# A change to a kernel

A Trainium2 kernel in raw Bass. Each change is traced through the code before it is run; then its result is given, and at the end why.

## The inputs

The reference program's inputs, by name, type and shape:

~~~text
x: float32 [50000, 256]
src: int32 [25000]
dst: int32 [25000]
edge_attr_20: float32 [25000, 20]
L0_gnn_Wf1: float32 [20, 256]
L0_gnn_bf1: float32 [256]
L0_gnn_Wf2: float32 [256, 256]
L0_gnn_bf2: float32 [256]
L0_gnn_Wu1: float32 [256, 256]
L0_gnn_bu1: float32 [256]
L0_gnn_Wu2: float32 [256, 256]
L0_gnn_bu2: float32 [256]
L0_gnn_gamma: float32 [256]
L0_gnn_beta: float32 [256]
L1_gnn_theta_w: float32 [256, 256]
L1_gnn_theta_b: float32 [256]
L1_gnn_phi_w: float32 [256, 256]
L1_gnn_phi_b: float32 [256]
~~~

## The kernel

This version passes the check below. Parts that the changes do not touch are left out, as marked.

~~~python
from contextlib import ExitStack
import concourse.bass as bass
from concourse import mybir
F32 = mybir.dt.float32
BF16 = mybir.dt.bfloat16
I32 = mybir.dt.int32
U32 = mybir.dt.uint32
ALU = mybir.AluOpType
ACT = mybir.ActivationFunctionType
P = 128
SUB = 4
TE = SUB * P
LO = 256
ROUND = 1.5 * 2.0 ** 31
SKIP = 65536.0
EPS = 1e-5
class Tile:
    def __init__(self, c, unroll=1, k=None):
        self.c, self.unroll, self.k = c, unroll, k
        self.n = c if k is None else k * unroll + c
    def slot(self, m):
        return self.c % m
    def turn(self, m):
        return self.c // m if self.k is None else self.k * (self.unroll // m) + self.c // m
def pipeline(eng, count, unroll, stages):
    lags = max(lag for lag, _ in stages)
    def step(c, k=None):
        for lag, body in stages:
            if k is not None or 0 <= c - lag < count:
                body(Tile(c - lag, unroll, k))
    first = lags + max(unroll, 2)
    rounds = (count - first) // unroll
    for c in range(first):
        step(c)
    with eng.Fori(0, rounds) as k:
        for j in range(unroll):
            step(first + j, k)
    for c in range(first + rounds * unroll, count + lags):
        step(c)
def wait(eng, sem, value, most=None):
    if isinstance(value, int):
        if most is not None:
            value = min(value, most)
        if value <= 0:
            return
    eng.wait_ge(sem, value)
def build(nc, x, src, dst, attr, wf1, bf1, wf2, bf2, wu1, bu1, wu2, bu2, gamma, beta,
          theta_w, theta_b, phi_w, phi_b, out):
    N, D = x.shape
    E, G = attr.shape
    KC = D // P
    NT = -(-E // TE)
    COLS = NT * SUB
    EP = NT * TE
    PAD_KEY = N + 47
    assert N <= PAD_KEY < LO * LO and KC == 2 and D == LO
    W0 = 24
    OTHER0, KEY0 = G, G + 2
    W1 = 4
    OTHER1, KEY1 = 0, 2
    R = 5
    SLOTS = 4
    NN = N // (P * R)
    TAIL = N - NN * P * R
    ZR = 2 * R
    NZ = N // (P * ZR)
    assert TAIL <= P and N - NZ * P * ZR == TAIL
    ctx = ExitStack()
    with ctx:
        def sb(name, shape, dt=F32):
            return ctx.enter_context(nc.sbuf_tensor(name, shape, dt))
        def ps(name, shape, dt=F32):
            return ctx.enter_context(nc.psum_tensor(name, shape, dt))
        def sem(name):
            return ctx.enter_context(nc.semaphore(name))
        sorted0 = nc.dram_tensor("sorted0", (EP + 1, W0), F32).ap()
        sorted1 = nc.dram_tensor("sorted1", (EP + 1, W1), F32).ap()
        d_tab = nc.dram_tensor("d_tab", (N, D), F32).ap()
        x1_tab = nc.dram_tensor("x1_tab", (N, D), F32).ap()
# ... lines 80 to 84 left out
        before = sb("before", [P, P])
# ... lines 86 to 102 left out
        bn_scale = sb("bn_scale", [P, D])
        bn_shift = sb("bn_shift", [P, D])
# ... lines 105 to 142 left out
        same = sb("same", [P, 2, TE])
        attr_t = sb("attr_t", [G, TE])
        gathered = sb("gathered", [P, 2, SUB, D])
        h1_xt = sb("h1_xt", [P, 4 * KC * TE])
        h1 = h1_xt[:, 0:2 * KC * TE].rearrange("p (s c e) -> p s c e", s=2, c=KC)
        xt = h1_xt[:, 2 * KC * TE:4 * KC * TE].rearrange("p (s c e) -> p s c e", s=2, c=KC)
        xt2 = h1
        attr_s = h1_xt[:, 0:COLS * G].rearrange("p (t g) -> p t g", g=G)
        msg = sb("msg", [P, KC, TE])
        agg = sb("agg", [P, 2, KC, TE])
        zt = sb("zt", [P, 2, KC, TE])
        d_rows = sb("d_rows", [P, 2, SUB, D])
        sq = sb("sq", [P, 2, SUB, D])
        acc_d = sb("acc_d", [P, SUB, D])
        acc_q = sb("acc_q", [P, SUB, D])
        node_x_all = sb("node_x_all", [P, SLOTS * R * D])
        node_d_all = sb("node_d_all", [P, SLOTS * R * D])
        node_x = node_x_all[:, :].rearrange("p (s r d) -> p s r d", s=SLOTS, r=R)
        node_d = node_d_all[:, :].rearrange("p (s r d) -> p s r d", s=SLOTS, r=R)
        pay0 = node_x_all[:, 0:COLS * W0].rearrange("p (t w) -> p t w", w=W0)
        gathered2 = node_d_all[:, 0:4 * SUB * D].rearrange("p (s g d) -> p s g d", s=4, g=SUB)
        stats = sb("stats", [P, SLOTS, R, 6])
        moment = sb("moment", [P, SLOTS, 5, R])
        spread = sb("spread", [P, SLOTS, 2, R])
        sd = sb("sd", [P, SLOTS, 2, R])
        inv = sb("inv", [P, SLOTS, 2, R])
        neg = sb("neg", [P, SLOTS, 2, R])
        bank = [ps(f"bank{i}", [P, TE]) for i in range(8)]
        s_pad = sem("padding_set")
        s_const = sem("constants_made")
# ... lines 173 to 177 left out
        s_fill = sem("d_tab_filled")
# ... lines 179 to 187 left out
        def sort_sems(a):
            return {k: sem(f"{k}{a}") for k in (
                "split", "parts_c", "hot_c", "counted", "prefix", "offset", "base_in", "parts_s", "hot_s",
                "high_bank", "high_ready", "ready", "tab_hi_ready", "tab_ready", "added", "looked_up",
                "place_found", "place_ready", "pay_ready")} | {
                    "scattered": [sem(f"scattered{a}_{i}") for i in range(2)]}
        sort_s = [sort_sems(0), sort_sems(1)]
        def layer_sems(a, names):
            return {k: sem(f"{k}{a}") for k in names} | {
                "edges_in": [sem(f"edges_in{a}_{i}") for i in range(4)],
                "gathered": [sem(f"gathered{a}_{i}") for i in range(2)],
                "scattered": [sem(f"rows_scattered{a}_{i}") for i in range(2)]}
        l0 = layer_sems(0, ("key_bank", "key_row", "attr_bank", "attr_t", "h1_bank", "h1", "xt_bank", "xt",
                            "filt_bank", "msg", "same", "agg", "z_bank", "z", "h_bank", "d", "sq", "stats",
                            "tails", "tail_step", "ends"))
        l1 = layer_sems(1, ("key_bank", "key_row", "xt_bank", "xt", "xt2_bank", "xt2", "e_bank", "e", "same",
                            "best", "best_bank", "sum", "stats", "mv", "spread", "sd", "inv", "neg", "rows",
                            "tails", "tail_step", "ends"))
        s_sum = sem("column_sums")
        s_bn = sem("batch_norm_step")
        s_bn_sd = sem("batch_norm_sd")
        s_bn_v = sem("batch_norm_variance")
        nd = {k: sem(f"node_{k}") for k in ("step", "stats", "mv", "spread", "sd", "inv", "neg", "rows")}
        nd_in = [sem(f"node_in_{i}") for i in range(SLOTS)]
        nd_out = [sem(f"node_out_{i}") for i in range(SLOTS)]
        s_pad_row = sem("pad_rows_written")
        s_order = sem("order_step")
        s_order_pe = sem("inversions_summed")
        s_in_order = sem("edges_stored_in_order")
        s_placed1 = sem("sorted1_complete")
        sorted_rows = [t[0:EP, :].rearrange("(t s p) w -> t p s w", s=SUB, p=P) for t in (sorted0, sorted1)]
        next_rows = [t[1:EP + 1, :].rearrange("(t s p) w -> t p s w", s=SUB, p=P) for t in (sorted0, sorted1)]
        def node_tiles(t):
            return t[0:NN * P * R, :].rearrange("(t p r) d -> t p r d", p=P, r=R)
        WT = [W0, W1]
        KEY = [KEY0, KEY1]
        OTHER = [OTHER0, OTHER1]
        FULL = E // COLS
        REST = E - FULL * COLS
        def halves(a):
            return part_i[:, a, :].rearrange("p (t s) -> p t s", s=SUB)
        block = ctx.enter_context(nc.Block())
        @block.sync
        def _(sp):
# ... lines 232 to 251 left out
            for j, b in enumerate((bu2, gamma, beta)):
                sp.dma_start(rows_b[:, j, :],
                             b.rearrange("(a d) -> a d", a=1).to_broadcast([P, D])).then_inc(s_w_in, 16)
            sp.wait_ge(s_const, 8)
            sp.dma_start(sorted0[EP:EP + 1, :], pad_row[:, :]).then_inc(s_pad_row, 16)
# ... lines 257 to 263 left out
            with sp.Fori(0, NZ) as t:
                sp.dma_start(zero_tiles[t], node_d_all[:, 0:ZR * D]).then_inc(s_fill, 16)
            sp.dma_start(d_tab[NZ * P * ZR:N, :], node_d_all[0:TAIL, 0:D]).then_inc(s_fill, 16)
            def load_edges(a, ly):
                def body(t):
# ... lines 269 to 280 left out
                                 allow_slow_non_contiguous=True).then_inc(ly["edges_in"][s], 16)
                return body
            pipeline(sp, NT, 4, [(0, load_edges(0, l0))])
            def load_nodes(t):
                s = t.slot(SLOTS)
                wait(sp, nd_out[s], t.turn(SLOTS) * 32)
                sp.dma_start(node_x[:, s, :, :], node_tiles(x)[t.n]).then_inc(nd_in[s], 16)
                sp.dma_start(node_d[:, s, :, :], node_tiles(d_tab)[t.n]).then_inc(nd_in[s], 16)
            sp.wait_ge(s_fill, 16 * (NZ + 1))
            for i in range(2):
                sp.wait_ge(l0["scattered"][i], 16 * SUB * ((NT + 1 - i) // 2))
            pipeline(sp, NN, SLOTS, [(0, load_nodes)])
            s = NN % SLOTS
            sp.wait_ge(nd_out[s], (NN // SLOTS) * 32)
            sp.dma_start(node_x[0:TAIL, s, 0, :], x[NN * P * R:N, :]).then_inc(nd_in[s], 16)
            sp.dma_start(node_d[0:TAIL, s, 0, :], d_tab[NN * P * R:N, :]).then_inc(nd_in[s], 16)
            sp.wait_ge(s_placed1, 1)
            pipeline(sp, NT, 4, [(0, load_edges(1, l1))])
        @block.gpsimd
        def _(pool):
# ... lines 301 to 313 left out
            def scatter_payload(a, so, table):
                def body(t):
                    s = t.slot(2)
                    pool.wait_ge(so["pay_ready"], t.n + 1)
                    pool.wait_ge(so["place_ready"], t.n + 1)
                    pool.nop(nofuse=True)
                    for g in range(SUB):
                        pool.indirect_dma_start(
                            out=table, out_offset=bass.IndirectOffsetOnAxis(
                                ap=place_i[:, s, g:g + 1].bitcast(U32), axis=0),
                            in_=pay_t[:, s, g, 0:WT[a]], in_offset=None).then_inc(so["scattered"][s], 16)
                return body
            def gather(idx, table, to, done):
                for g in range(SUB):
                    pool.indirect_dma_start(
                        out=to[:, g, :], out_offset=None, in_=table,
                        in_offset=bass.IndirectOffsetOnAxis(ap=idx[g], axis=0)).then_inc(done, 16)
            def scatter_tails(table, ready, rows, sems):
                def body(t):
                    s = t.slot(2)
                    pool.wait_ge(ready[0], ready[1] * (t.n + 1))
                    pool.nop(nofuse=True)
                    for g in range(SUB):
                        pool.indirect_dma_start(
                            out=table, out_offset=bass.IndirectOffsetOnAxis(
                                ap=tail_i[:, t.slot(4), g:g + 1].bitcast(U32), axis=0),
                            in_=rows[:, s, g, :], in_offset=None, bounds_check=N - 1,
                            oob_is_err=False).then_inc(sems[s], 16)
                return body
            pipeline(pool, NT, 2, [(0, scatter_payload(0, sort_s[0], sorted0))])
            def gather0(t):
                s = t.slot(2)
                wait(pool, l0["xt_bank"], 2 * (t.n - 1))
                pool.wait_ge(l0["ends"], t.n + 1)
                pool.nop(nofuse=True)
                gather([ends_i[:, t.slot(4), 0, g:g + 1].bitcast(U32) for g in range(SUB)], x,
                       gathered[:, s], l0["gathered"][s])
            pool.wait_ge(s_fill, 16 * (NZ + 1))
            pipeline(pool, NT, 4, [(0, gather0), (3, scatter_tails(d_tab, (l0["d"], 2), d_rows, l0["scattered"]))])
            pool.wait_ge(s_in_order, 16)
# ... lines 354 to 358 left out
            def gather1(t):
                s = t.slot(2)
                wait(pool, l1["xt_bank"], 2 * (t.n - 1))
                wait(pool, l1["sum"], 2 * (t.n - 3))
                pool.wait_ge(l1["ends"], t.n + 1)
                pool.nop(nofuse=True)
                q = t.slot(4)
                gather([ends_i[:, q, 0, g:g + 1].bitcast(U32) for g in range(SUB)], x1_tab,
                       gathered[:, s], l1["gathered"][s])
                gather([ends_i[:, q, 1, g:g + 1].bitcast(U32) for g in range(SUB)], x1_tab,
                       gathered2[:, q], l1["gathered"][s])
            for s in range(SLOTS):
                pool.wait_ge(nd_out[s], 32 * ((NN + 1 + SLOTS - 1 - s) // SLOTS))
            pipeline(pool, NT, 4, [(0, gather1), (3, scatter_tails(out, (l1["rows"], 1), sq, l1["scattered"]))])
            for i in range(2):
# ... lines 374 to 378 left out
        def _(pe):
            def sort(a, so):
                pe.matmul(tab_bank[:, :], zeros_b[:, 0:P], zeros_b[:, :], start=True, stop=False, skip_group_check=True)
                def add_counts(s, last_sem):
                    for g in range(SUB):
                        for c in range(2):
                            mm = pe.matmul(tab_bank[:, c * LO:(c + 1) * LO], hot_hi[:, s, g, c * P:(c + 1) * P],
                                           hot_lo[:, s, g, :], start=False, stop=(g == SUB - 1 and c == 1),
                                           skip_group_check=True)
                    mm.then_inc(last_sem, 1)
                def count(t):
                    pe.wait_ge(so["hot_c"], t.n + 1)
                    add_counts(t.slot(2), so["counted"])
                pipeline(pe, NT, 2, [(0, count)])
                pe.wait_ge(so["prefix"], 4)
                pe.matmul(off_bank[:, 0:2], before[:, :], tot[:, :], start=True, stop=False, skip_group_check=True)
                pe.matmul(off_bank[:, 1:2], ones[:, 0:P], tot[:, 0:1], start=False, stop=True,
                          skip_group_check=True).then_inc(so["offset"], 1)
                pe.wait_ge(so["prefix"], 7)
                pe.matmul(tab_bank[:, 0:LO], ident[:, :], base[:, 0, :], start=True, stop=False, skip_group_check=True)
                pe.matmul(tab_bank[:, LO:2 * LO], ident[:, :], base[:, 1, :], start=False, stop=False,
                          skip_group_check=True).then_inc(so["base_in"], 1)
                def high_rows(t):
                    wait(pe, so["high_ready"], t.n - 1)
                    for g in range(SUB):
                        mm = pe.transpose(high_bank[t.slot(2)][:, g * P:(g + 1) * P],
                                          high_b[:, bass.ds(t.n * SUB + g, 1)].to_broadcast([P, P]), ident_b[:, :])
                    mm.then_inc(so["high_bank"], 1)
                def look_up(t):
                    s = t.slot(2)
                    pe.wait_ge(so["tab_ready"], t.n + 1)
                    pe.wait_ge(so["hot_s"], t.n + 1)
                    add_counts(s, so["added"])
                    pe.wait_ge(so["ready"], t.n + 1)
                    wait(pe, so["place_found"], t.n - 1)
                    for g in range(SUB):
                        to = bank[4 + 2 * s + g // 2][:, (g % 2) * LO:(g % 2 + 1) * LO]
                        for c in range(2):
                            hot = hot_hi_t[:, s, c, g * P:(g + 1) * P]
                            pe.matmul(to, hot, tab_hi[:, s, c * LO:(c + 1) * LO], start=(c == 0), stop=False)
                            pe.matmul(to, hot, tab_lo[:, s, c * LO:(c + 1) * LO], start=False, stop=False)
                        for e in range(g + 1):
                            mm = pe.matmul(to, earlier[:, s, e, g * P:(g + 1) * P], hot_lo[:, s, e, :],
                                           start=False, stop=(e == g))
                    mm.then_inc(so["looked_up"], 1)
                pipeline(pe, NT, 2, [(0, high_rows), (1, look_up)])
# ... lines 425 to 445 left out
            L = l0
            def keys_attrs(t):
                wait(pe, L["msg"], 2 * (t.n - 1))
                wait(pe, L["key_row"], t.n)
                pe.wait_ge(L["edges_in"][t.slot(4)], 32 * t.turn(4) + 32)
                for g in range(SUB):
                    mm = pe.transpose(bank[4][:, g * P:(g + 1) * P],
                                      edge[:, t.slot(4), g, KEY0:KEY0 + 1].to_broadcast([P, P]), ident[:, :])
                mm.then_inc(L["key_bank"], 1)
                wait(pe, L["attr_t"], t.n)
                for g in range(SUB):
                    mm = pe.transpose(bank[5][0:G, g * P:(g + 1) * P], edge[:, t.slot(4), g, 0:G], ident[:, :])
                mm.then_inc(L["attr_bank"], 1)
            def update_in(t):
                s = t.slot(2)
                pe.wait_ge(L["agg"], 2 * (t.n + 1))
                for o in range(KC):
                    wait(pe, L["z"], 2 * (t.n - 1) + o + 1)
# ... lines 464 to 486 left out
            def filter_in(t):
                pe.wait_ge(L["attr_t"], t.n + 1)
                for o in range(KC):
                    if o == 0:
                        wait(pe, L["h1"], 2 * (t.n - 1) + 1)
                    else:
                        wait(pe, L["z"], 2 * (t.n - 2) + 1)
                    pe.matmul(bank[6 if o == 0 else 0][:, :], wf1_s[:, o * P:(o + 1) * P], attr_t[:, :],
                              start=True, stop=True).then_inc(L["h1_bank"], 1)
# ... lines 496 to 528 left out
            M = l1
# ... lines 530 to 550 left out
            def edge_mlp(t):
                s = t.slot(2)
                pe.wait_ge(M["xt"], 2 * (t.n + 1))
                pe.wait_ge(M["xt2"], 2 * (t.n + 1))
                for o in range(KC):
                    wait(pe, M["e"], 2 * (t.n - 1) + o + 1)
                    for c in range(KC):
                        pe.matmul(bank[5 + o][:, :], w_dst[:, c, o * P:(o + 1) * P], xt2[:, s, c, :],
                                  start=(c == 0), stop=False)
                        mm = pe.matmul(bank[5 + o][:, :], w_src[:, c, o * P:(o + 1) * P], xt[:, s, c, :],
                                       start=False, stop=(c == KC - 1))
                    mm.then_inc(M["e_bank"], 1)
# ... lines 563 to 576 left out
        def _(act):
# ... lines 578 to 588 left out
            def sort(a, so, pay):
                def high_copy(t):
                    s = t.slot(2)
                    act.wait_ge(so["high_bank"], t.n + 1)
                    wait(act, so["ready"], t.n - 1)
                    act.copy(high_row[:, s, :], high_bank[s]).then_inc(so["high_ready"], 1)
                def lay_out(t):
                    s = t.slot(2)
                    wait(act, so["scattered"][s], 64 * t.turn(2))
                    act.copy(pay_t[:, s, :, 0:WT[a]],
                             pay[:, bass.ds(t.n * SUB, SUB), :]).then_inc(so["pay_ready"], 1)
                pipeline(act, NT, 2, [(0, high_copy), (1, lay_out)])
# ... lines 601 to 604 left out
            L = l0
            def keys_attrs(t):
                s = t.slot(2)
                wait(act, L["same"], t.n - 1)
                if not (t.k is None and t.c == 0):
                    act.wait_ge(L["key_row"], t.n)
                    act.copy(key_row[:, s, 0:1], key_row[:, 1 - s, TE:TE + 1])
                act.wait_ge(L["key_bank"], t.n + 1)
                act.copy(key_row[:, s, 1:TE + 1], bank[4][:, :]).then_inc(L["key_row"], 1)
                act.wait_ge(L["attr_bank"], t.n + 1)
                act.copy(attr_t[:, :], bank[5][0:G, :]).then_inc(L["attr_t"], 1)
            def silu_z(t):
                s = t.slot(2)
                wait(act, L["h_bank"], 2 * (t.n - 1))
                for o in range(KC):
                    act.wait_ge(L["z_bank"], 2 * t.n + o + 1)
                    act.activation(zt[:, s, o, :], bank[o][:, :], ACT.Silu, bias=cols[:, 2, o:o + 1]).then_inc(L["z"], 1)
            def squares(t):
                s = t.slot(2)
                wait(act, L["stats"], t.n - 1)
                for g in range(SUB):
                    if g % 2 == 0:
                        act.wait_ge(L["d"], 2 * t.n + g // 2 + 1)
                    act.activation(sq[:, s, g, :], d_rows[:, s, g, :], ACT.Square,
                                   scale=is_last[:, t.slot(4), g:g + 1]).then_inc(L["sq"], 1)
            def silu_h1(t):
                s = t.slot(2)
                wait(act, L["filt_bank"], 2 * (t.n - 1))
                for o in range(KC):
                    act.wait_ge(L["h1_bank"], 2 * t.n + o + 1)
                    act.activation(h1[:, s, o, :], bank[6 if o == 0 else 0][:, :], ACT.Silu,
                                   bias=cols[:, 0, o:o + 1]).then_inc(L["h1"], 1)
            def copy_xt(t):
                s = t.slot(2)
                wait(act, L["msg"], 2 * (t.n - 1))
                for c in range(KC):
                    act.wait_ge(L["xt_bank"], 2 * t.n + c + 1)
                    act.copy(xt[:, s, c, :], bank[1 + c][:, :]).then_inc(L["xt"], 1)
# ... lines 643 to 645 left out
            def roots(t, rows=P, r=R):
                s = t.slot(SLOTS)
                act.wait_ge(nd["spread"], t.n + 1)
                act.activation(sd[0:rows, s, :, 0:r], spread[0:rows, s, :, 0:r], ACT.Sqrt).then_inc(nd["sd"], 1)
            def norm_rows(t, rows=P, r=R):
                s = t.slot(SLOTS)
                act.wait_ge(nd["neg"], t.n + 1)
                for j in range(r):
                    act.activation(node_x[0:rows, s, j, :], node_d[0:rows, s, j, :], ACT.Identity,
                                   scale=inv[0:rows, s, 1, j:j + 1], bias=neg[0:rows, s, 1, j:j + 1])
                for j in range(r):
                    mm = act.activation(node_d[0:rows, s, j, :], node_d[0:rows, s, j, :], ACT.Identity,
                                        scale=inv[0:rows, s, 0, j:j + 1], bias=neg[0:rows, s, 0, j:j + 1])
                mm.then_inc(nd["rows"], 1)
            def store_nodes(t):
                s = t.slot(SLOTS)
                act.wait_ge(nd["rows"], t.n + 1)
                act.dma_start(node_tiles(x1_tab)[t.n], node_d[:, s, :, :]).then_inc(nd_out[s], 16)
                act.dma_start(node_tiles(out)[t.n], node_x[:, s, :, :]).then_inc(nd_out[s], 16)
            pipeline(act, NN, SLOTS, [(0, roots), (1, norm_rows), (2, store_nodes)])
            roots(Tile(NN), TAIL, 1)
            norm_rows(Tile(NN), TAIL, 1)
            s = NN % SLOTS
            act.wait_ge(nd["rows"], NN + 1)
            act.dma_start(x1_tab[NN * P * R:N, :], node_d[0:TAIL, s, 0, :]).then_inc(nd_out[s], 16)
            act.dma_start(out[NN * P * R:N, :], node_x[0:TAIL, s, 0, :]).then_inc(nd_out[s], 16)
            with act.If(act.value_load(out_of_order_i[0:1, 0:1]) > 0):
                sort(1, sort_s[1], pay1)
            M = l1
            def best_norm(t):
                s = t.slot(2)
                act.wait_ge(M["spread"], t.n + 1)
                act.activation(sd[:, s, 0, 0:SUB], spread[:, s, 0, 0:SUB], ACT.Sqrt).then_inc(M["sd"], 1)
                act.wait_ge(M["neg"], t.n + 1)
                wait(act, M["scattered"][s], 64 * t.turn(2))
                for g in range(SUB):
                    mm = act.activation(sq[:, s, g, :], d_rows[:, s, g, :], ACT.Identity,
                                        scale=inv[:, s, 0, g:g + 1], bias=neg[:, s, 0, g:g + 1])
                mm.then_inc(M["rows"], 1)
            def copies(t):
# ... lines 686 to 697 left out
                act.wait_ge(M["key_bank"], t.n + 1)
                act.copy(key_row[:, s, 1:TE + 1], bank[7][:, :]).then_inc(M["key_row"], 1)
            def relu_e(t):
                s = t.slot(2)
                wait(act, M["best"], 2 * (t.n - 1))
                for o in range(KC):
                    act.wait_ge(M["e_bank"], 2 * t.n + o + 1)
                    act.activation(zt[:, s, o, :], bank[5 + o][:, :], ACT.Relu, bias=cols[:, 5, o:o + 1]).then_inc(M["e"], 1)
            pipeline(act, NT, 4, [(0, copies), (2, best_norm), (1, relu_e)])
        @block.vector
        def _(dve):
# ... lines 709 to 711 left out
            dve.memset(other_i[:, :, :], 0).then_inc(s_pad, 1)
            dve.memset(node_d_all[:, 0:ZR * D], 0.0).then_inc(s_zero, 1)
            dve.memset(zeros_b[:, :], 0.0).then_inc(s_const_v, 1)
            dve.memset(acc_d[:, :, :], 0.0)
# ... lines 716 to 726 left out
            def split(a, so):
                dve.tensor_scalar(part_i[:, 0, :], key_i[:, a, :], 8, None, ALU.logical_shift_right)
                dve.tensor_scalar(part_i[:, 1, :], key_i[:, a, :], LO - 1, None, ALU.bitwise_and).then_inc(so["split"], 1)
                dve.wait_ge(so["split"], 1)
                dve.tensor_copy(part_f[:, :, 0, :], halves(0))
                dve.tensor_copy(high_b[:, :], part_i[:, 0, :])
                dve.tensor_copy(part_f[:, :, 1, :], halves(1)).then_inc(so["split"], 1)
                dve.wait_ge(so["split"], 2)
            def one_hots(t, so, parts_sem, hot_sem):
                s = t.slot(2)
                dve.tensor_copy(parts[:, s, :, :], part_f[:, bass.ds(t.n, 1), :, :].rearrange(
                    "p a c s -> p (a c) s")).then_inc(so[parts_sem], 1)
                dve.wait_ge(so[parts_sem], t.n + 1)
                for g in range(SUB):
                    dve.tensor_scalar(hot_hi[:, s, g, :], iota_b[:, :], parts[:, s, 0, g:g + 1], None, ALU.is_equal)
                    mm = dve.tensor_scalar(hot_lo[:, s, g, :], iota_b[:, :], parts[:, s, 1, g:g + 1], None, ALU.is_equal)
                mm.then_inc(so[hot_sem], 1)
            def sort(a, so):
                def count(t):
                    wait(dve, so["counted"], t.n - 1)
                    one_hots(t, so, "parts_c", "hot_c")
                pipeline(dve, NT, 2, [(0, count)])
                dve.wait_ge(so["counted"], NT)
                dve.tensor_copy(cnt_s[:, :, :], tab_bank[:, :].rearrange("p (c k) -> p c k", c=2)).then_inc(so["prefix"], 1)
                dve.wait_ge(so["prefix"], 1)
                for c in range(2):
                    mm = dve.tensor_tensor_scan(incl[:, c, :], ones[:, :], cnt_s[:, c, :], 0.0, ALU.mult, ALU.add)
                mm.then_inc(so["prefix"], 1)
                dve.wait_ge(so["prefix"], 2)
                dve.tensor_tensor(base[:, :, :], incl[:, :, :], cnt_s[:, :, :], ALU.subtract).then_inc(so["prefix"], 1)
                dve.tensor_copy(tot[:, :], incl[:, :, LO - 1]).then_inc(so["prefix"], 1)
                dve.wait_ge(so["offset"], 1)
                dve.tensor_copy(off[:, :], off_bank[:, 0:2]).then_inc(so["prefix"], 1)
                dve.wait_ge(so["prefix"], 5)
                for c in range(2):
                    dve.tensor_scalar(base[:, c, :], base[:, c, :], off[:, c:c + 1], None, ALU.add).then_inc(so["prefix"], 1)
                def prepare(t):
                    s = t.slot(2)
                    wait(dve, so["looked_up"], t.n - 1)
                    one_hots(t, so, "parts_s", "hot_s")
                    dve.wait_ge(so["high_ready"], t.n + 1)
                    for c in range(2):
                        dve.tensor_scalar(hot_hi_t[:, s, c, :], high_row[:, s, :], row_id[:, c:c + 1], None, ALU.is_equal)
                    for e in range(SUB):
                        mm = dve.scalar_tensor_tensor(
                            out=earlier[:, s, e, e * P:(e + 1) * P], in0=high_row[:, s, e * P:(e + 1) * P],
                            scalar=parts[:, s, 0, e:e + 1], in1=before_b[:, :], op0=ALU.is_equal, op1=ALU.mult)
                        if e < SUB - 1:
                            mm = dve.tensor_scalar(earlier[:, s, e, (e + 1) * P:TE], high_row[:, s, (e + 1) * P:TE],
                                                   parts[:, s, 0, e:e + 1], None, ALU.is_equal)
                    mm.then_inc(so["ready"], 1)
                def read_table(t):
                    s = t.slot(2)
                    if t.k is None and t.c == 0:
                        dve.wait_ge(so["base_in"], 1)
                    else:
                        dve.wait_ge(so["added"], t.n)
                    wait(dve, so["looked_up"], t.n - 1)
                    dve.tensor_scalar(tab_hi[:, s, :], tab_bank[:, :], ROUND, ROUND, ALU.add,
                                      ALU.subtract).then_inc(so["tab_hi_ready"], 1)
                    dve.wait_ge(so["tab_hi_ready"], t.n + 1)
                    dve.tensor_tensor(tab_lo[:, s, :], tab_bank[:, :], tab_hi[:, s, :],
                                      ALU.subtract).then_inc(so["tab_ready"], 1)
                def find_place(t):
                    s = t.slot(2)
                    dve.wait_ge(so["looked_up"], t.n + 1)
                    for g in range(SUB):
                        mm = dve.tensor_tensor_reduce(
                            out=picked[:, g, :], in0=bank[4 + 2 * s + g // 2][:, (g % 2) * LO:(g % 2 + 1) * LO],
                            in1=hot_lo[:, s, g, :], scale=1.0, scalar=0.0, op0=ALU.mult, op1=ALU.add,
                            accum_out=place_f[:, s, g:g + 1])
                    mm.then_inc(so["place_found"], 1)
                    dve.wait_ge(so["place_found"], t.n + 1)
                    wait(dve, so["scattered"][s], 64 * t.turn(2))
                    dve.tensor_copy(place_i[:, s, :], place_f[:, s, :]).then_inc(so["place_ready"], 1)
                pipeline(dve, NT, 2, [(1, read_table), (2, find_place), (0, prepare)])
# ... lines 803 to 805 left out
            dve.wait_ge(s_order, 1)
            dve.tensor_reduce(out_of_order[:, 0:1], inversions[:, :], mybir.AxisListType.X, ALU.add).then_inc(s_order, 1)
            dve.wait_ge(s_order_pe, 1)
            dve.tensor_scalar(out_of_order_i[:, 0:1], bank[7][:, 0:1], 1.0, None, ALU.min).then_inc(s_order, 1)
# ... lines 810 to 816 left out
            dve.wait_ge(s_h0, 1)
            dve.tensor_tensor(h0[:, :], bank[5][:, 0:D], rows_b[:, 0, :], ALU.add).then_inc(s_h0_v, 1)
            dve.wait_ge(s_h0_v, 1)
            dve.tensor_tensor(shift[:, :], rows_b[:, 0, :], h0[:, :], ALU.subtract).then_inc(s_h0_v, 1)
            sort(0, sort_s[0])
            def ends(t, L, other, n):
                q = t.slot(4)
                wait(dve, L["gathered"][t.slot(2)], 64 * n * (t.turn(2) - 1))
                dve.wait_ge(L["edges_in"][q], 32 * t.turn(4) + 32)
                dve.tensor_copy(ends_i[:, q, 0:n, :], edge[:, q, :, other:other + n].rearrange("p g n -> p n g")).then_inc(L["ends"], 1)
            def tails(t, L, key):
                q = t.slot(4)
                wait(dve, L["scattered"][t.slot(2)], 64 * (t.turn(2) - 1))
                dve.wait_ge(L["edges_in"][q], 32 * t.turn(4) + 32)
                dve.tensor_tensor(goes_on[:, :], edge[:, q, :, key], next_key[:, q, :], ALU.is_equal).then_inc(L["tail_step"], 1)
                dve.wait_ge(L["tail_step"], 2 * t.n + 1)
                dve.scalar_tensor_tensor(out=tail_f[:, q, :], in0=goes_on[:, :], scalar=SKIP, in1=edge[:, q, :, key],
                                         op0=ALU.mult, op1=ALU.add).then_inc(L["tail_step"], 1)
                dve.wait_ge(L["tail_step"], 2 * t.n + 2)
                dve.tensor_scalar(is_last[:, q, :], tail_f[:, q, :], N - 0.5, None, ALU.is_lt)
                dve.tensor_copy(tail_i[:, q, :], tail_f[:, q, :]).then_inc(L["tails"], 1)
            def compare_keys(t, L):
                s = t.slot(2)
                dve.wait_ge(L["key_row"], t.n + 1)
                dve.tensor_tensor(same[:, s, :], key_row[:, s, 1:TE + 1], key_row[:, s, 0:TE], ALU.is_equal).then_inc(L["same"], 1)
            L = l0
            def d_and_stats(t):
                s, q = t.slot(2), t.slot(4)
                wait(dve, L["scattered"][s], 64 * t.turn(2))
                wait(dve, L["sq"], 4 * (t.n - 1))
                for j in range(2):
                    dve.wait_ge(L["h_bank"], 2 * t.n + j + 1)
                    dve.tensor_tensor(d_rows[:, s, 2 * j:2 * j + 2, :],
                                      bank[2 + j][:, :].rearrange("p (g d) -> p g d", g=2),
                                      shift[:, :].rearrange("p (a d) -> p a d", a=1).to_broadcast([P, 2, D]),
                                      ALU.add).then_inc(L["d"], 1)
                wait(dve, L["stats"], t.n)
                for g in range(SUB):
                    if g % 2 == 0:
                        dve.wait_ge(L["d"], 2 * t.n + g // 2 + 1)
                    dve.scalar_tensor_tensor(out=acc_d[:, g, :], in0=d_rows[:, s, g, :], scalar=is_last[:, q, g:g + 1],
                                             in1=acc_d[:, g, :], op0=ALU.mult, op1=ALU.add)
                dve.wait_ge(L["sq"], 4 * (t.n + 1))
                dve.tensor_tensor(acc_q[:, :, :], acc_q[:, :, :], sq[:, s, :, :], ALU.add).then_inc(L["stats"], 1)
            def keys0(t):
                tails(t, L, KEY0)
                compare_keys(t, L)
            def sum_messages(t):
                s = t.slot(2)
                wait(dve, L["z_bank"], 2 * (t.n - 1))
                for c in range(KC):
                    dve.wait_ge(L["filt_bank"], 2 * t.n + c + 1)
                    dve.wait_ge(L["xt"], 2 * t.n + c + 1)
                    dve.scalar_tensor_tensor(out=msg[:, c, :], in0=bank[3 + c][:, :], scalar=cols[:, 1, c:c + 1],
                                             in1=xt[:, s, c, :], op0=ALU.add, op1=ALU.mult).then_inc(L["msg"], 1)
                if not (t.k is None and t.c == 0):
                    dve.wait_ge(L["agg"], 2 * t.n)
                dve.wait_ge(L["same"], t.n + 1)
                for c in range(KC):
                    dve.wait_ge(L["msg"], 2 * t.n + c + 1)
                    first = 0.0 if t.k is None and t.c == 0 else agg[:, 1 - s, c, TE - 1:TE]
                    dve.tensor_tensor_scan(agg[:, s, c, :], same[:, s, :], msg[:, c, :], first, ALU.mult,
                                           ALU.add).then_inc(L["agg"], 1)
            pipeline(dve, NT, 4, [(0, lambda t: ends(t, L, OTHER0, 1)), (4, d_and_stats), (1, keys0), (2, sum_messages)])
            steps = [0]
            def bn(ins):
                steps[0] += 1
                ins.then_inc(s_bn, 1)
                dve.wait_ge(s_bn, steps[0])
            dve.wait_ge(s_sum, 1)
            bn(dve.tensor_scalar(bn_sum[:, :, :], bank[7][:, :].rearrange("p (j d) -> p j d", j=2), 1.0 / N, None, ALU.mult))
            bn(dve.tensor_tensor(bn_mean[:, :], bn_sum[:, 0, :], bn_sum[:, 0, :], ALU.mult))
            bn(dve.tensor_tensor(bn_mean[:, :], bn_sum[:, 1, :], bn_mean[:, :], ALU.subtract))
            bn(dve.tensor_scalar(bn_mean[:, :], bn_mean[:, :], 0.0, EPS, ALU.max, ALU.add))
            dve.tensor_copy(bn_tmp[:, :], bn_mean[:, :]).then_inc(s_bn_v, 1)
            dve.wait_ge(s_bn_sd, 1)
            bn(dve.reciprocal(bn_tmp[:, :], bn_tmp[:, :]))
            bn(dve.tensor_tensor(bn_scale[:, :], bn_tmp[:, :], rows_b[:, 1, :], ALU.mult))
            bn(dve.tensor_tensor(bn_tmp[:, :], bn_sum[:, 0, :], bn_scale[:, :], ALU.mult))
            bn(dve.tensor_tensor(bn_shift[:, :], rows_b[:, 2, :], bn_tmp[:, :], ALU.subtract))
            def moments(sem_of, t, s, rows, r):
                st = stats[0:rows, s, 0:r, :].rearrange("p r k -> p k r")
                mo = moment[0:rows, s, :, 0:r]
                dve.wait_ge(sem_of["stats"], t.n + 1)
                dve.tensor_tensor(mo[:, 0, :], st[:, 1, :], st[:, 4, :], ALU.add)
                dve.tensor_tensor(mo[:, 1, :], st[:, 1, :], st[:, 4, :], ALU.subtract)
                dve.tensor_tensor(mo[:, 2, :], st[:, 2, :], st[:, 5, :], ALU.add).then_inc(sem_of["mv"], 1)
                dve.wait_ge(sem_of["mv"], 3 * t.n + 1)
                dve.scalar_tensor_tensor(out=mo[:, 3, :], in0=mo[:, 1, :], scalar=0.25, in1=mo[:, 1, :],
                                         op0=ALU.mult, op1=ALU.mult).then_inc(sem_of["mv"], 1)
                dve.wait_ge(sem_of["mv"], 3 * t.n + 2)
                dve.scalar_tensor_tensor(out=mo[:, 4, :], in0=mo[:, 2, :], scalar=1.0 / D, in1=mo[:, 3, :],
                                         op0=ALU.mult, op1=ALU.add).then_inc(sem_of["mv"], 1)
                dve.wait_ge(sem_of["mv"], 3 * t.n + 3)
            def node(t, rows=P, r=R):
                s = t.slot(SLOTS)
                xr, dr = node_x[0:rows, s, 0:r, :], node_d[0:rows, s, 0:r, :]
                def wide(v):
                    return v[0:rows, :].rearrange("p (a d) -> p a d", a=1).to_broadcast([rows, r, D])
                dve.wait_ge(nd_in[s], 32 * t.turn(SLOTS) + 32)
                dve.tensor_tensor(dr, dr, wide(bn_scale), ALU.mult).then_inc(nd["step"], 1)
                dve.wait_ge(nd["step"], 3 * t.n + 1)
                dve.scalar_tensor_tensor(out=dr, in0=xr, scalar=2.0, in1=dr, op0=ALU.mult, op1=ALU.add).then_inc(nd["step"], 1)
                dve.wait_ge(nd["step"], 3 * t.n + 2)
                dve.tensor_tensor(dr, dr, wide(bn_shift), ALU.add).then_inc(nd["step"], 1)
                dve.wait_ge(nd["step"], 3 * t.n + 3)
                for j in range(r):
                    mm = dve.bn_stats(stats[0:rows, s, j, :], node_d[0:rows, s, j, :])
                mm.then_inc(nd["stats"], 1)
                moments(nd, t, s, rows, r)
                dve.tensor_scalar(spread[0:rows, s, 0, 0:r], moment[0:rows, s, 4, 0:r], EPS, None, ALU.add)
                dve.tensor_scalar(spread[0:rows, s, 1, 0:r], moment[0:rows, s, 4, 0:r], 1.0 + EPS, EPS * EPS,
                                  ALU.mult, ALU.add).then_inc(nd["spread"], 1)
            def node_scales(t, rows=P, r=R):
                s = t.slot(SLOTS)
                dve.wait_ge(nd["sd"], t.n + 1)
                dve.reciprocal(inv[0:rows, s, :, 0:r], sd[0:rows, s, :, 0:r]).then_inc(nd["inv"], 1)
                dve.wait_ge(nd["inv"], t.n + 1)
                for j in range(2):
                    mm = dve.scalar_tensor_tensor(out=neg[0:rows, s, j, 0:r], in0=moment[0:rows, s, 0, 0:r], scalar=-0.5,
                                                  in1=inv[0:rows, s, j, 0:r], op0=ALU.mult, op1=ALU.mult)
                mm.then_inc(nd["neg"], 1)
            pipeline(dve, NN, SLOTS, [(0, node), (1, node_scales)])
            node(Tile(NN), TAIL, 1)
            node_scales(Tile(NN), TAIL, 1)
            with dve.If(dve.value_load(out_of_order_i[0:1, 0:1]) > 0):
                split(1, sort_s[1])
                sort(1, sort_s[1])
            M = l1
            dve.memset(key_row[:, 0, 0:1], -1.0).then_inc(s_prep, 1)
            dve.wait_ge(s_prep, 2)
            def last_rows(t):
                s = t.slot(2)
                wait(dve, M["rows"], t.n - 1)
                for j in range(2):
                    dve.wait_ge(M["best_bank"], 2 * t.n + j + 1)
                    dve.tensor_tensor(d_rows[:, s, 2 * j:2 * j + 2, :],
                                      bank[7 if j == 0 else 0][:, :].rearrange("p (g d) -> p g d", g=2),
                                      gathered2[:, t.slot(4), 2 * j:2 * j + 2, :], ALU.add).then_inc(M["sum"], 1)
                for g in range(SUB):
                    dve.wait_ge(M["sum"], 2 * t.n + g // 2 + 1)
                    mm = dve.bn_stats(stats[:, s, g, :], d_rows[:, s, g, :])
                mm.then_inc(M["stats"], 1)
                moments(M, t, s, P, SUB)
                dve.tensor_scalar(spread[:, s, 0, 0:SUB], moment[:, s, 4, 0:SUB], EPS, None, ALU.add).then_inc(M["spread"], 1)
                dve.wait_ge(M["sd"], t.n + 1)
                dve.reciprocal(inv[:, s, 0, 0:SUB], sd[:, s, 0, 0:SUB]).then_inc(M["inv"], 1)
                dve.wait_ge(M["inv"], t.n + 1)
                dve.scalar_tensor_tensor(out=neg[:, s, 0, 0:SUB], in0=moment[:, s, 0, 0:SUB], scalar=-0.5,
                                         in1=inv[:, s, 0, 0:SUB], op0=ALU.mult, op1=ALU.mult).then_inc(M["neg"], 1)
            def keys1(t):
                tails(t, M, KEY1)
                compare_keys(t, M)
            def max_edges(t):
                s = t.slot(2)
                wait(dve, M["best_bank"], 2 * (t.n - 1))
                dve.wait_ge(M["same"], t.n + 1)
                if not (t.k is None and t.c == 0):
                    dve.wait_ge(M["best"], 2 * t.n)
                for o in range(KC):
                    dve.wait_ge(M["e"], 2 * t.n + o + 1)
                    first = 0.0 if t.k is None and t.c == 0 else agg[:, 1 - s, o, TE - 1:TE]
                    dve.tensor_tensor_scan(agg[:, s, o, :], same[:, s, :], zt[:, s, o, :], first, ALU.mult,
                                           ALU.max).then_inc(M["best"], 1)
            pipeline(dve, NT, 4, [(0, lambda t: ends(t, M, OTHER1, 2)), (3, last_rows), (1, keys1), (2, max_edges)])
_INS = ['x', 'src', 'dst', 'edge_attr_20', 'L0_gnn_Wf1', 'L0_gnn_bf1', 'L0_gnn_Wf2', 'L0_gnn_bf2', 'L0_gnn_Wu1',
        'L0_gnn_bu1', 'L0_gnn_Wu2', 'L0_gnn_bu2', 'L0_gnn_gamma', 'L0_gnn_beta', 'L1_gnn_theta_w', 'L1_gnn_theta_b',
        'L1_gnn_phi_w', 'L1_gnn_phi_b']
_OUTS = [((50000, 256), 'float32')]
def kernel(**inputs):
# ... lines 987 to 992 left out
    for name in _INS:
        a = _np.ascontiguousarray(inputs[name])
        arrays[f"in_{name}_dram"] = a
        args.append(nc.dram_tensor(f"in_{name}_dram", a.shape, _mybir.dt.from_np(a.dtype), kind="ExternalInput").ap())
    for i, (shape, dtype) in enumerate(_OUTS):
        dt = _mybir.dt.from_np(_np.dtype(dtype))
        args.append(nc.dram_tensor(f"out_{i}_dram", shape, dt, kind="ExternalOutput").ap())
# ... lines 1000 to 1003 left out
~~~

## The check

Each version is built for the chip and then run in the instruction-level simulator with its race detector on. The run must end, and the outputs must be finite and agree with the reference within bounds. A version can fail by a data race, a semaphore race, a deadlock, NaN or inf, wrong values, a read of memory that it has not written, or a refusal by the build. The simulator fills memory that was never written with NaN and refuses most reads of bytes that still belong to an earlier tile.

## Change 1, to the kernel above

~~~diff
--- before.py
+++ after.py
@@ -59,7 +59,7 @@
     W1 = 4
     OTHER1, KEY1 = 0, 2
     R = 5
-    SLOTS = 4
+    SLOTS = 6
     NN = N // (P * R)
     TAIL = N - NN * P * R
     ZR = 2 * R
@@ -149,18 +149,19 @@
         xt2 = h1
         attr_s = h1_xt[:, 0:COLS * G].rearrange("p (t g) -> p t g", g=G)
         msg = sb("msg", [P, KC, TE])
-        agg = sb("agg", [P, 2, KC, TE])
-        zt = sb("zt", [P, 2, KC, TE])
-        d_rows = sb("d_rows", [P, 2, SUB, D])
-        sq = sb("sq", [P, 2, SUB, D])
+        layer_all = sb("layer_all", [P, 8 * KC * TE])
+        agg, zt = (layer_all[:, 2 * i * KC * TE:2 * (i + 1) * KC * TE].rearrange("p (s c e) -> p s c e", s=2, c=KC)
+                   for i in range(2))
+        d_rows, sq = (layer_all[:, 2 * i * KC * TE:2 * (i + 1) * KC * TE].rearrange("p (s g d) -> p s g d", s=2, g=SUB)
+                      for i in range(2, 4))
         acc_d = sb("acc_d", [P, SUB, D])
         acc_q = sb("acc_q", [P, SUB, D])
         node_x_all = sb("node_x_all", [P, SLOTS * R * D])
-        node_d_all = sb("node_d_all", [P, SLOTS * R * D])
+        node_d_all = layer_all[:, 0:SLOTS * R * D]
         node_x = node_x_all[:, :].rearrange("p (s r d) -> p s r d", s=SLOTS, r=R)
-        node_d = node_d_all[:, :].rearrange("p (s r d) -> p s r d", s=SLOTS, r=R)
+        node_d = node_d_all.rearrange("p (s r d) -> p s r d", s=SLOTS, r=R)
         pay0 = node_x_all[:, 0:COLS * W0].rearrange("p (t w) -> p t w", w=W0)
-        gathered2 = node_d_all[:, 0:4 * SUB * D].rearrange("p (s g d) -> p s g d", s=4, g=SUB)
+        gathered2 = node_x_all[:, 0:4 * SUB * D].rearrange("p (s g d) -> p s g d", s=4, g=SUB)
         stats = sb("stats", [P, SLOTS, R, 6])
         moment = sb("moment", [P, SLOTS, 5, R])
         spread = sb("spread", [P, SLOTS, 2, R])
@@ -201,13 +202,14 @@
                             "filt_bank", "msg", "same", "agg", "z_bank", "z", "h_bank", "d", "sq", "stats",
                             "tails", "tail_step", "ends"))
         l1 = layer_sems(1, ("key_bank", "key_row", "xt_bank", "xt", "xt2_bank", "xt2", "e_bank", "e", "same",
-                            "best", "best_bank", "sum", "stats", "mv", "spread", "sd", "inv", "neg", "rows",
+                            "best", "best_bank", "sum", "stats", "sums", "square", "variance", "spread", "sd", "inv", "neg", "rows",
                             "tails", "tail_step", "ends"))
         s_sum = sem("column_sums")
         s_bn = sem("batch_norm_step")
         s_bn_sd = sem("batch_norm_sd")
         s_bn_v = sem("batch_norm_variance")
-        nd = {k: sem(f"node_{k}") for k in ("step", "stats", "mv", "spread", "sd", "inv", "neg", "rows")}
+        nd = {k: sem(f"node_{k}") for k in ("scaled", "summed", "z", "stats", "sums", "square", "variance", "spread", "sd",
+                                            "inv", "neg", "rows")}
         nd_in = [sem(f"node_in_{i}") for i in range(SLOTS)]
         nd_out = [sem(f"node_out_{i}") for i in range(SLOTS)]
         s_pad_row = sem("pad_rows_written")
@@ -840,6 +842,7 @@
                 dve.wait_ge(L["key_row"], t.n + 1)
                 dve.tensor_tensor(same[:, s, :], key_row[:, s, 1:TE + 1], key_row[:, s, 0:TE], ALU.is_equal).then_inc(L["same"], 1)
             L = l0
+            dve.wait_ge(s_fill, 16 * (NZ + 1))
             def d_and_stats(t):
                 s, q = t.slot(2), t.slot(4)
                 wait(dve, L["scattered"][s], 64 * t.turn(2))
@@ -894,51 +897,71 @@
             bn(dve.tensor_tensor(bn_scale[:, :], bn_tmp[:, :], rows_b[:, 1, :], ALU.mult))
             bn(dve.tensor_tensor(bn_tmp[:, :], bn_sum[:, 0, :], bn_scale[:, :], ALU.mult))
             bn(dve.tensor_tensor(bn_shift[:, :], rows_b[:, 2, :], bn_tmp[:, :], ALU.subtract))
-            def moments(sem_of, t, s, rows, r):
+            def row_sums(of, t, s, rows=P, r=R):
                 st = stats[0:rows, s, 0:r, :].rearrange("p r k -> p k r")
                 mo = moment[0:rows, s, :, 0:r]
-                dve.wait_ge(sem_of["stats"], t.n + 1)
+                dve.wait_ge(of["stats"], t.n + 1)
                 dve.tensor_tensor(mo[:, 0, :], st[:, 1, :], st[:, 4, :], ALU.add)
                 dve.tensor_tensor(mo[:, 1, :], st[:, 1, :], st[:, 4, :], ALU.subtract)
-                dve.tensor_tensor(mo[:, 2, :], st[:, 2, :], st[:, 5, :], ALU.add).then_inc(sem_of["mv"], 1)
-                dve.wait_ge(sem_of["mv"], 3 * t.n + 1)
+                dve.tensor_tensor(mo[:, 2, :], st[:, 2, :], st[:, 5, :], ALU.add).then_inc(of["sums"], 1)
+            def row_square(of, t, s, rows=P, r=R):
+                mo = moment[0:rows, s, :, 0:r]
+                dve.wait_ge(of["sums"], t.n + 1)
                 dve.scalar_tensor_tensor(out=mo[:, 3, :], in0=mo[:, 1, :], scalar=0.25, in1=mo[:, 1, :],
-                                         op0=ALU.mult, op1=ALU.mult).then_inc(sem_of["mv"], 1)
-                dve.wait_ge(sem_of["mv"], 3 * t.n + 2)
+                                         op0=ALU.mult, op1=ALU.mult).then_inc(of["square"], 1)
+            def row_variance(of, t, s, rows=P, r=R):
+                mo = moment[0:rows, s, :, 0:r]
+                dve.wait_ge(of["square"], t.n + 1)
                 dve.scalar_tensor_tensor(out=mo[:, 4, :], in0=mo[:, 2, :], scalar=1.0 / D, in1=mo[:, 3, :],
-                                         op0=ALU.mult, op1=ALU.add).then_inc(sem_of["mv"], 1)
-                dve.wait_ge(sem_of["mv"], 3 * t.n + 3)
-            def node(t, rows=P, r=R):
+                                         op0=ALU.mult, op1=ALU.add).then_inc(of["variance"], 1)
+            def wide(v, rows, r):
+                return v[0:rows, :].rearrange("p (a d) -> p a d", a=1).to_broadcast([rows, r, D])
+            def node_scale(t, rows=P, r=R):
+                s = t.slot(SLOTS)
+                dr = node_d[0:rows, s, 0:r, :]
+                dve.wait_ge(nd_in[s], 32 * t.turn(SLOTS) + 32)
+                dve.tensor_tensor(dr, dr, wide(bn_scale, rows, r), ALU.mult).then_inc(nd["scaled"], 1)
+            def node_sum(t, rows=P, r=R):
                 s = t.slot(SLOTS)
                 xr, dr = node_x[0:rows, s, 0:r, :], node_d[0:rows, s, 0:r, :]
-                def wide(v):
-                    return v[0:rows, :].rearrange("p (a d) -> p a d", a=1).to_broadcast([rows, r, D])
-                dve.wait_ge(nd_in[s], 32 * t.turn(SLOTS) + 32)
-                dve.tensor_tensor(dr, dr, wide(bn_scale), ALU.mult).then_inc(nd["step"], 1)
-                dve.wait_ge(nd["step"], 3 * t.n + 1)
-                dve.scalar_tensor_tensor(out=dr, in0=xr, scalar=2.0, in1=dr, op0=ALU.mult, op1=ALU.add).then_inc(nd["step"], 1)
-                dve.wait_ge(nd["step"], 3 * t.n + 2)
-                dve.tensor_tensor(dr, dr, wide(bn_shift), ALU.add).then_inc(nd["step"], 1)
-                dve.wait_ge(nd["step"], 3 * t.n + 3)
+                dve.wait_ge(nd["scaled"], t.n + 1)
+                dve.scalar_tensor_tensor(out=dr, in0=xr, scalar=2.0, in1=dr, op0=ALU.mult, op1=ALU.add).then_inc(nd["summed"], 1)
+            def node_shift(t, rows=P, r=R):
+                s = t.slot(SLOTS)
+                dr = node_d[0:rows, s, 0:r, :]
+                dve.wait_ge(nd["summed"], t.n + 1)
+                dve.tensor_tensor(dr, dr, wide(bn_shift, rows, r), ALU.add).then_inc(nd["z"], 1)
+            def node_stats(t, rows=P, r=R):
+                s = t.slot(SLOTS)
+                dve.wait_ge(nd["z"], t.n + 1)
                 for j in range(r):
                     mm = dve.bn_stats(stats[0:rows, s, j, :], node_d[0:rows, s, j, :])
                 mm.then_inc(nd["stats"], 1)
-                moments(nd, t, s, rows, r)
+            def node_spread(t, rows=P, r=R):
+                s = t.slot(SLOTS)
+                dve.wait_ge(nd["variance"], t.n + 1)
                 dve.tensor_scalar(spread[0:rows, s, 0, 0:r], moment[0:rows, s, 4, 0:r], EPS, None, ALU.add)
                 dve.tensor_scalar(spread[0:rows, s, 1, 0:r], moment[0:rows, s, 4, 0:r], 1.0 + EPS, EPS * EPS,
                                   ALU.mult, ALU.add).then_inc(nd["spread"], 1)
-            def node_scales(t, rows=P, r=R):
+            def node_inverse(t, rows=P, r=R):
                 s = t.slot(SLOTS)
                 dve.wait_ge(nd["sd"], t.n + 1)
                 dve.reciprocal(inv[0:rows, s, :, 0:r], sd[0:rows, s, :, 0:r]).then_inc(nd["inv"], 1)
+            def node_negative(t, rows=P, r=R):
+                s = t.slot(SLOTS)
                 dve.wait_ge(nd["inv"], t.n + 1)
                 for j in range(2):
                     mm = dve.scalar_tensor_tensor(out=neg[0:rows, s, j, 0:r], in0=moment[0:rows, s, 0, 0:r], scalar=-0.5,
                                                   in1=inv[0:rows, s, j, 0:r], op0=ALU.mult, op1=ALU.mult)
                 mm.then_inc(nd["neg"], 1)
-            pipeline(dve, NN, SLOTS, [(0, node), (1, node_scales)])
-            node(Tile(NN), TAIL, 1)
-            node_scales(Tile(NN), TAIL, 1)
+            def of_nodes(stage):
+                return lambda t, rows=P, r=R: stage(nd, t, t.slot(SLOTS), rows, r)
+            stages = [(0, node_scale), (1, of_nodes(row_sums)), (2, node_inverse), (0, node_sum), (1, of_nodes(row_square)),
+                      (2, node_negative), (0, node_shift), (1, of_nodes(row_variance)), (0, node_stats), (1, node_spread)]
+            pipeline(dve, NN, SLOTS, stages)
+            for stage in (node_scale, node_sum, node_shift, node_stats, of_nodes(row_sums), of_nodes(row_square),
+                          of_nodes(row_variance), node_spread, node_inverse, node_negative):
+                stage(Tile(NN), TAIL, 1)
             with dve.If(dve.value_load(out_of_order_i[0:1, 0:1]) > 0):
                 split(1, sort_s[1])
                 sort(1, sort_s[1])
@@ -957,7 +980,10 @@
                     dve.wait_ge(M["sum"], 2 * t.n + g // 2 + 1)
                     mm = dve.bn_stats(stats[:, s, g, :], d_rows[:, s, g, :])
                 mm.then_inc(M["stats"], 1)
-                moments(M, t, s, P, SUB)
+                row_sums(M, t, s, P, SUB)
+                row_square(M, t, s, P, SUB)
+                row_variance(M, t, s, P, SUB)
+                dve.wait_ge(M["variance"], t.n + 1)
                 dve.tensor_scalar(spread[:, s, 0, 0:SUB], moment[:, s, 4, 0:SUB], EPS, None, ALU.add).then_inc(M["spread"], 1)
                 dve.wait_ge(M["sd"], t.n + 1)
                 dve.reciprocal(inv[:, s, 0, 0:SUB], sd[:, s, 0, 0:SUB]).then_inc(M["inv"], 1)
~~~

### Trace

1. The hunks, in order.
- `SLOTS = 6`: deepens the node ring. It touches `node_x`, `node_d`, `stats`, `moment`, `spread`, `sd`, `inv`, `neg`, `nd_in` and `nd_out`.
- `layer_all`: one buffer of 8·KC·TE floats now holds `agg`, `zt`, `d_rows` and `sq`. `node_d_all` becomes a view of its first SLOTS·R·D floats, and `gathered2` moves to `node_x_all`.
- Semaphore names: `mv` becomes `sums`, `square`, `variance`; `step` becomes `scaled`, `summed`, `z`.
- Vector stream: a new `dve.wait_ge(s_fill, 16 * (NZ + 1))` before the layer 0 pipeline.
- `node`, `node_scales` and `moments` are split into ten stages over lags 0, 1 and 2, and the tail runs them in turn.
- `last_rows`: calls the three moment stages and waits on `variance`.

2. Layout. KC = 2, TE = 512, D = 256, so `layer_all` has 8192 floats per partition: `agg` 0–2047, `zt` 2048–4095, `d_rows` 4096–6143, `sq` 6144–8191. `node_d_all` takes 6·5·256 = 7680, which fits. A node slot is 1280 floats: slot 3 is 3840–5119, slot 4 is 5120–6399, slot 5 is 6400–7679. `d_rows` slot 0 is 4096–5119 and slot 1 is 5120–6143; `sq` slot 0 is 6144–7167 and slot 1 is 7168–8191. `gathered2` needs 4096 of the 7680 floats of `node_x_all`. The old `node_d_all` (5120 floats) is gone and `node_x_all` grows by 2560, so space falls. The change adds ten semaphores.

3. Does the zero fill survive? The memset covers 0–2559, which is all of `agg` and the start of `zt`, and the sync queue's DMAs read it under `s_fill`. Vector writes `agg` only after the new wait for the full 16·(NZ+1). Scalar writes `zt` after `z_bank`, whose matmuls follow `update_in`'s `pe.wait_ge(L["agg"], 2 * (t.n + 1))`. Both writers are behind the fill. The sync queue issues the fill before `load_edges`, so the new wait asks for nothing that depends on layer 0.

4. Ring counts. With N = 50000, NN = 78 and TAIL = 80. On sync, first = 6 and rounds = (78−6)//6 = 12, which ends exactly at tile 77. On vector and scalar, lags = 2, first = 8, rounds = 11, then c = 74..79 unrolled. With k, n = 6k + c and turn = k + c//6, which agree. The tail slot is 78 % 6 = 0 and its wait is 13·32 = 416: tiles 0, 6, ..., 72 are 13 stores of two DMAs. Correct.

5. Split stages, one vector step c: scale(c), sums(c−1), inverse(c−2), sum(c), square(c−1), negative(c−2), shift(c), variance(c−1), stats(c), spread(c−1). `row_sums` of c−1 waits for `stats` = c, incremented by the previous step's last lag-0 stage. `node_inverse` of c−2 waits for `sd`, which scalar gives after `spread` of c−2, issued in the previous step. Each dependent vector pair has its own semaphore counted one per tile, so same-engine reads after writes are waited for. The Trainium skill's VectorE page says that DRAIN does not make such a read safe. No cycle appears; the tail calls the stages in dependency order and `of_nodes` passes rows and r.

6. In layer 1, `gather1` writes `gathered2` in `node_x_all`. Gpsimd first waits on every `nd_out[s]` for 32·((NN+1+5−s)//6): 14 turns for slot 0, 13 for the others. That covers the stores of both `node_x` and `node_d`. The writers of `agg`, `zt`, `d_rows` and `sq` follow `e`, `e_bank` and `xt`, which need those gathers. This end is ordered. The definition of `pay1` is left out, so its placement is not judged.

7. Now the other end: what keeps `load_nodes` behind layer 0's uses of the aliased bytes? Sync waits for `s_fill` and for both `l0["scattered"]` at full count, then issues loads of tiles 0..5. For those `t.turn(SLOTS) * 32` is 0, and `wait` returns with no wait. These lines are printed in full and the diff does not alter them.

8. What does `scattered` prove? The last scatter waits on `(l0["d"], 2)`, so on `d` = 2·NT. The full count therefore proves that all `d_rows` were written and that the scatters' reads of them are over. `agg` and `zt` are finished by then too, since they lead to `h_bank` and so to `d`.

9. Does it also prove that `d_rows` and `sq` are finished with? After the `d` increments, `d_and_stats` still runs four `scalar_tensor_tensor` with `in0=d_rows[:, s, g, :]`, then waits for `sq` = 4·NT and reads `sq[:, s, :, :]`, incrementing `stats`. Scalar's `squares` waits on `d`, reads `d_rows` and writes `sq`. Neither gpsimd's scatter nor sync waits on `sq` or `stats`. Nothing orders these last-tile accesses before the node loads.

10. Both parities of NT−1. If the last slot is 0, `d_rows` 4096–5119 lies in node slot 3 and `sq` 6144–7167 lies in slots 4 and 5. If it is 1, `d_rows` 5120–6143 lies in slot 4, and `sq` 7168–7679 lies in slot 5. So sync's unwaited DMAs into `node_d` slots 3 to 5 write bytes that vector and scalar may still be reading or writing for tile NT−1.

11. Could another chain close it? Vector's later `node_scale` waits on `nd_in`, which orders vector after the load, not the load after vector. `s_sum` and the batch-norm steps gate vector only; sync never waits on them. Before the change `node_d_all` was separate memory, so `scattered` was enough.

12. Weighing. The fill, the ring counts, the stage split and layer 1 hold. The entry of the node phase does not: the DMA write into `node_d` slots 3–5 is unordered against the last tile's accumulation and squares. Scatter latency may often hide it, which would keep the values right, but the missing order exists on every schedule, and a detector of unordered accesses should report it before any value is compared. The forecast is a data race on `layer_all`.

Verdict before the run: it fails with a data race (chance of passing: 9 in 100).

### Result

The version failed with a data race.

~~~text
RaceCondition: Single-core race (core 0)
WRITE(layer_all) without proper synchronization with prior op READ(layer_all) which is DVE instruction #2730, but this WRITE is only synchronized with DVE instructions through #2729. The current op is SDMA packets on HWDGE queue of SP (qSPDynamicHW) engines 0,1,2,3,4,5,6,7,8,9,10,11,12,13,14,15 (#174 on engine 0).
Prior Instruction I-6181 : DVE TensorScalarPtr wait:S[d0]>=97 out=[dt.float32@acc_d_set:[[1024, 128], [1, 256]]] in=[dt.float32@layer_all_set+4096:[[8192, 128], [1, 256]], dt.float32@is_last_set:[[16, 128], [1, 1]], dt.float32@acc_d_set:[[1024, 128], [1, 256]]] op0=AluOpType.mult reverse0=False op1=AluOpType.add reverse1=False apply_transpose=False is_tensor_scalar_addr=False is_scalar_tensor_tensor=True is_tensor_tensor_scan=False negate_second_output=False 
Current Instruction I-205 :  SP DMACopy out=[dt.float32@layer_all_set+3840:[[8192, 128], [1, 1280]]] in=[dt.float32@d_tab_set+491520:[[1280, 128], [1, 1280]]] queue=qSPDynamicHW mode=Copy oob_is_err=True cce_op=AluOpType.bypass single_packet=False ant_dge_precooked=True  update:S[node_in_3]+=16
~~~

## Trying a fix

Steps 9 and 10 found this. Wait 97 = 2·48+1 makes I-6181 tile 48's first accumulation, reading `d_rows` slot 0 at 4096; I-205 writes node slot 3 at 3840–5119. Sync needs `l0["stats"]` at NT, since that increment also follows every square.

~~~diff
--- before.py
+++ after.py
@@ -292,4 +292,5 @@
             for i in range(2):
                 sp.wait_ge(l0["scattered"][i], 16 * SUB * ((NT + 1 - i) // 2))
+            sp.wait_ge(l0["stats"], NT)
             pipeline(sp, NN, SLOTS, [(0, load_nodes)])
             s = NN % SLOTS
~~~

The last `stats` increment follows the four accumulations on vector and the wait for `sq` at 4·NT, so it covers all remaining accesses to `d_rows` and `sq`; `agg` and `zt` end earlier. Vector reaches NT without any node load, so no cycle arises, and no space or semaphore is added. The remaining risk is a later fault in the ten-stage node phase or in layer 1, which this race may have hidden. Chance of passing: 88 in 100.

The patched version passed the check.

The run confirms that waiting for `stats` at NT closes the reported race in the simulator; the patched version was not run on a chip. The patch cures the fault and keeps the change whole. It gives up an overlap: loads of `node_x` and node slots 0 to 2, which share no bytes with `d_rows` or `sq`, also wait. That `agg` and `zt` end earlier rests partly on left-out TensorE lines.

## Why change 1 failed

An aliased write must be ordered after the last reads and writes of the old bytes; the rule comes from the code and the message. A chip is exposed too: the Trainium skill's architecture overview calls unsynchronised access to the same memory a real hazard. Whether timing would hide it is not run.

The trace in hindsight. Steps 8 to 10 decided it: full `scattered` counts prove `d` = 2·NT but not the later reads of `d_rows` and the writes and reads of `sq`. The run settles the pair for slot 3; the overlaps in slots 4 and 5 belong to the same gap and are not named.

The float ranges of step 2, on which step 10 rests, hold.

Step 11's "gate vector only" fits `s_sum` and `s_bn` in the printed lines, but not every batch-norm semaphore: vector raises `s_bn_v` and then waits for `s_bn_sd`, so the other side of that exchange lies in left-out lines. The finding needs only that sync waits on none of them before the node loads, directly or through a chain of waits. Step 8's chain to `h_bank` rests on left-out TensorE lines, which does not alter the finding. The patched version's pass supports steps 3 to 6 in the simulator.

To carry over. When a buffer is re-laid over another phase's tiles, list every reader and writer of the old bytes on each engine, and check that the new writer is ordered after all of them, for instance by its own wait or through a chain of waits. A semaphore raised when the data was produced or scattered does not by itself cover accesses issued after it.
